# A change to a kernel

A Trainium2 kernel in raw Bass. Each change is traced through the code before it is run; then its result is given, and at the end why.

## The inputs

From the reference program:

~~~python
kernel_name = 'mk_xattn_ffn_d1_seqx_r4_4895b5'
~~~

The reference program's inputs, by name, type and shape:

~~~text
x: float32 [16, 112, 512]
ctx_2048: float32 [16, 375, 512]
mask_1xSxS2_ff0: float32 [1, 112, 375]
L0_xattn_Wq: float32 [512, 2048]
L0_xattn_bq: float32 [2048]
L0_xattn_Wk: float32 [512, 512]
L0_xattn_bk: float32 [512]
L0_xattn_Wv: float32 [512, 512]
L0_xattn_bv: float32 [512]
L0_xattn_Wo: float32 [2048, 512]
L0_xattn_qn_w: float32 [128]
L0_xattn_kn_w: float32 [128]
L0_ffn_router_w: float32 [512, 8]
L0_ffn_gate_w: float32 [8, 512, 512]
L0_ffn_up_w: float32 [8, 512, 512]
L0_ffn_down_w: float32 [8, 512, 512]
L0_ffn_shared_gate_w: float32 [512, 512]
L0_ffn_shared_up_w: float32 [512, 512]
L0_ffn_shared_down_w: float32 [512, 512]
~~~

## The kernel

This version passes the check below. Parts that the changes do not touch are left out, as marked.

~~~python
from contextlib import ExitStack
import numpy as np
import concourse.bass as bass
from concourse import mybir
F32 = mybir.dt.float32
F32R = mybir.dt.float32r
BF16 = mybir.dt.bfloat16
I32 = mybir.dt.int32
U32 = mybir.dt.uint32
ALU = mybir.AluOpType
ACT = mybir.ActivationFunctionType
AX_X = mybir.AxisListType.X
B, S, H = 16, 112, 512
SE = 375
NH, NKV, HD = 16, 4, 128
G = NH // NKV
KC = H // 128
KT = 3
TK = SE // KT
SE_EVEN = SE + SE % 2
LN_EPS, RMS_EPS = 1e-5, 1e-6
TOK = B * S
NT = TOK // 128
F = 512
# ... lines 25 to 31 stand in the diff
def held_at(e):
    return (e + HELD_FIRST) % E
def wait(eng, sem, value):
    if not isinstance(value, int) or value > 0:
        eng.wait_ge(sem, value)
def wait_apart(eng, passed, sem, value):
    eng.wait_ge(sem, value)
    eng.sem_inc(passed, 1)
def xattn_ffn_kernel(nc, x, ctxT, mask, wq, bq_rows, wk, bk_rows, wv, bv_cols, qn_col, kn_col, wo,
                     router, expert_w, shared_w, out):
    with ExitStack() as outer:
        def sb(name, shape, dt=F32, into=outer):
            return into.enter_context(nc.sbuf_tensor(name, shape, dt))
        def psum(name, shape, dt=F32):
            return outer.enter_context(nc.psum_tensor(name, shape, dt))
        def sem(name):
            return outer.enter_context(nc.semaphore(name))
# ... lines 49 to 51 left out
        a_small = ExitStack()
        bk_sb = sb("bk_sb", [TK, NKV * HD], F32, a_small)
        squares = sb("squares", [128, G * HD], BF16, a_small)
        a_small.close()
        router_sb = sb("router_sb", [128, KC, E])
        below = sb("below", [128, 128], BF16)
        ones = sb("ones", [128, 128], BF16)
        iota_e = sb("iota_e", [128, NT, E])
        slot_row = sb("slot_row", [128, SLOTS])
        chosen_b = sb("chosen_b", [128, NT, E], BF16)
        seen_b = sb("seen_b", [128, NT + 1, E], BF16)
        logits = sb("logits", [128, NT, E])
        best = sb("best", [128, NT])
        spare = sb("spare", [128, NT, E])
        lowest_at = sb("lowest_at", [128, NT])
        count_i = sb("count_i", [128, 3, E], I32)
        padded = sb("padded", [128, E])
        start = sb("start", [128, E + 1])
# ... lines 70 to 76 left out
        c_phase = ExitStack()
        expert_sb = sb("expert_sb", [128, E, 3, KC, F], F32, c_phase)
        block_in = sb("block_in", [128, H], F32, c_phase)
        blockT = sb("blockT", [128, KC, 128], F32, c_phase)
        emid_sb = sb("emid_sb", [128, F], F32, c_phase)
        emidT = sb("emidT", [128, FC, 128], F32, c_phase)
        y_out = sb("y_out", [128, H], F32, c_phase)
        c_phase.close()
        d_phase = ExitStack()
        gathered = sb("gathered", [128, NT, H], F32, d_phase)
        base = sb("base", [128, NT, H], F32, d_phase)
        d_phase.close()
        wq_part = [sb(f"wq_{n}", [128, KC, NH * HD], F32R) for n in ("hi", "lo")]
        wide_part = wq_part
        a_phase = ExitStack()
        def a_sb(name, shape, dt=F32):
# ... lines 93 to 108 stand in the diff
        v_part = [[a_sb(f"v_{n}{p}", [TK, KT, NKV * HD], F32R) for n in ("hi", "lo")] for p in range(2)]
        qT_part = [a_sb(f"qT_{n}", [128, G * S], F32R) for n in ("hi", "lo")]
        o_sb = a_sb("o_sb", [128, G * S])
        with ExitStack() as early:
            stage = [sb(f"stage{i}", [128, PIECE], F32, early) for i in range(2)]
        probs = a_sb("probs", [S, G, SE])
# ... lines 115 to 135 stand in the diff
        mT_part = [sb(f"mT_{n}", [128, FC, 128], F32R, b2_phase) for n in ("hi", "lo")]
        mid_sb = sb("mid_sb", [128, F], F32, b2_phase)
        gate_sb = sb("gate_sb", [128, F], F32, b2_phase)
        b2_phase.close()
        b_phase.close()
        attended = nc.dram_tensor("attended", [128, NH, TOK], F32, kind="Internal").ap()
        h_dram = nc.dram_tensor("h_rows", [TOK, H], F32, kind="Internal").ap()
        xs_dram = nc.dram_tensor("xs_rows", [SLOTS * 128, H], F32, kind="Internal").ap()
        x2_dram = nc.dram_tensor("x2_rows", [TOK, H], F32, kind="Internal").ap()
        y_dram = nc.dram_tensor("y_rows", [SLOTS * 128, H], F32, kind="Internal").ap()
        bn, mv, ln_var, ln_rs = small[0:S, 0:6], small[0:S, 6:8], small[0:S, 8:9], small[0:S, 9:10]
        bn128, mv128, ln_var128, ln_rs128 = small[:, 0:6], small[:, 6:8], small[:, 8:9], small[:, 9:10]
        q_ss, q_ms, q_rs = (small[0:S, 12 + 4 * i:16 + 4 * i] for i in range(3))
        k_ss, k_ms, k_rs = (small[0:TK, 24 + 4 * i:28 + 4 * i] for i in range(3))
        top, neg_top, total, inv_total = (small[0:S, 36 + 4 * i:40 + 4 * i] for i in range(4))
# ... lines 151 to 156 left out
        stage_loaded = [sem(f"stage_loaded{i}") for i in range(2)]
        consts_loaded, mask_loaded, ctx_loaded, x_loaded, o_stored = (
            sem(n) for n in ("consts_loaded", "mask_loaded", "ctx_loaded", "x_loaded", "o_stored"))
        w_hi, w_lo, made = sem("w_hi"), sem("w_lo"), sem("made")
        key_padded = sem("key_padded")
        ident_zeroed, ident_made, qws_made = sem("ident_zeroed"), sem("ident_made"), sem("qws_made")
        ctx_hi, ctx_lo = sem("ctx_hi"), sem("ctx_lo")
        ln_stats, ln_step, ln_rsqrt, x_normed, x_turned, xT_hi, xT_lo = (
            sem(n) for n in ("ln_stats", "ln_step", "ln_rsqrt", "x_normed", "x_turned", "xT_hi", "xT_lo"))
        q_proj, q_biased, q_squared, q_mean, q_rsqrt, q_normed, q_turned, qT_hi, qT_lo = (
            sem(n) for n in ("q_proj", "q_biased", "q_squared", "q_mean", "q_rsqrt", "q_normed", "q_turned", "qT_hi", "qT_lo"))
        k_proj, k_biased, k_squared, k_mean, k_rsqrt, k_normed, k_turned, kT_hi, kT_lo = (
            sem(n) for n in ("k_proj", "k_biased", "k_squared", "k_mean", "k_rsqrt", "k_normed", "k_turned", "kT_hi", "kT_lo"))
        v_proj, v_hi, v_lo = sem("v_proj"), sem("v_hi"), sem("v_lo")
        scored, masked, negated, exped, inverted, p_normed, p_turned, pT_hi, pT_lo, pv_done, o_made = (
            sem(n) for n in ("scored", "masked", "negated", "exped", "inverted", "p_normed", "p_turned",
# ... lines 173 to 179 stand in the diff
        tables, score_made, counted, plan, placed, owners, zeroed, rows_zeroed, shared_hi, shared_lo = (
            sem(n) for n in ("tables", "score_made", "counted", "plan", "placed", "owners", "zeroed", "rows_zeroed",
                             "shared_hi", "shared_lo"))
        h2_turned, hT_hi, hT_lo, gated, upped, silued, mid_made, mid_turned, mT_hi, mT_lo, shared_out, shared_added = (
            sem(n) for n in ("h2_turned", "hT_hi", "hT_lo", "gated", "upped", "silued", "mid_made", "mid_turned",
                             "mT_hi", "mT_lo", "shared_out", "shared_added"))
        xs_made = sem("xs_made")
        e_turned, eT_copied, e_gated, e_upped, e_silued, e_mid, e_mid_turned, e_midT, e_down, y_made = (
            sem(n) for n in ("e_turned", "eT_copied", "e_gated", "e_upped", "e_silued", "e_mid",
                             "e_mid_turned", "e_midT", "e_down", "y_made"))
# ... lines 190 to 199 stand in the diff
        pieces = [(wk_part, None, wk), (wv_part, None, wv)] + [(wq_part, c, wq) for c in range(KC)]
        K_PIECE, V_PIECE, Q_PIECE = 1, 2, len(pieces)
        V_TILE = {0: 0, 1: 1, 3: 2}
        V_BEFORE = {0: 0, 1: 1, 2: 2, 3: 2}
# ... lines 204 to 214 left out
        def run(eng, slot, tail):
            for g in range(NKV):
                slot(-1, 1, g, False, True)
            for b in range(2):
                for g in range(NKV):
                    slot(b, b % 2, g, True, True)
            with eng.Fori(1, B // 2 - 1) as pair:
                for p in range(2):
                    for g in range(NKV):
                        slot(2 * pair + p, p, g, True, True)
            for b in range(B - 2, B):
                for g in range(NKV):
                    slot(b, b % 2, g, True, b < B - 1)
            tail()
        def steps(eng, n, step):
# ... lines 230 to 232 left out
            with eng.Fori(1, pairs) as pair:
# ... lines 234 to 237 left out
        def through(i, p, each=16):
            return (each // 2) * (i - p) + each
        def column(t, i):
            return t[:, bass.ds(i, 1)]
        def layer(t, i):
# ... lines 243 to 261 stand in the diff
                    sp.wait_ge(at_lo, i + 1)
                    sp.dma_start(at_raw[:], attended[:, :, bass.ds((i + 1) * 128, 128)]).then_inc(at_loaded, 16)
                if not first:
                    store_h(i - 1, 1 - p)
            def store_h(i, p):
# ... lines 267 to 274 stand in the diff
                             shared_w[n].rearrange("(c p) n -> p c n", p=128)).then_inc(shared_loaded[n], 16)
# ... lines 276 to 294 stand in the diff
                    load_block(sp, j + 1)
                if not first:
                    store_y(j - 1)
            def store_y(j):
                sp.wait_ge(y_made, j + 1)
                sp.dma_start(rows(y_dram, j), y_out[:]).then_inc(y_stored, 16)
# ... lines 301 to 317 stand in the diff
            pool.wait_ge(pv_done, 4 * B)
            make_tables(pool)
            def rsqrt(i, p, first, last):
                pool.wait_ge(b_var, i + 1)
# ... lines 322 to 324 left out
            pool.wait_ge(rows_zeroed, 16)
            def scatter(i, p, first, last):
                wait_apart(pool, pool_passed, xs_made, i + 1)
# ... lines 328 to 333 stand in the diff
                nc.gpsimd.indirect_dma_start(out=gathered[:, i, :], out_offset=None, in_=y_dram[:, :],
                                             in_offset=bass.IndirectOffsetOnAxis(ap=place_i[:, i:i + 1], axis=0)).then_inc(rows_gathered[i // GATHERS], 16)
        def make_tables(pool):
            nc.gpsimd.memset(zeros[:], 0.0).then_inc(zeroed, 1)
            nc.gpsimd.memset(ones[:], 1.0).then_inc(tables, 1)
            nc.gpsimd.memset(below[:], 1.0).then_inc(tables, 1)
            nc.gpsimd.memset(seen_b[:], 0.0).then_inc(tables, 1)
            nc.gpsimd.iota(iota_e[:], pattern=[[0, NT], [1, E]], base=0, channel_multiplier=0, allow_small_or_imprecise_dtypes=True).then_inc(tables, 1)
            nc.gpsimd.iota(slot_row[:], pattern=[[128, SLOTS]], base=0, channel_multiplier=0, allow_small_or_imprecise_dtypes=True).then_inc(tables, 1)
            pool.wait_ge(tables, 5)
# ... lines 344 to 358 stand in the diff
                nc.scalar.copy(hT_f[:].rearrange("p c n -> p (c n)"), turn_ps[:]).then_inc(hT_copied, 1)
            steps(act, NT, tile)
            copy_hT(NT - 1)
            for n in range(3):
                act.wait_ge(shared_loaded[n], 16)
                act.wait_ge(projected, NT)
                nc.scalar.copy(wide_part[0][:, n, :], shared_raw[n][:]).then_inc(shared_hi, 1)
            def hT_high(i):
# ... lines 367 to 372 stand in the diff
                act.wait_ge(gated, i + 1)
                wait(act, mid_made, i)
                nc.scalar.activation(gate_sb[:], score_ps[0][:], ACT.Silu).then_inc(silued, 1)
                if not last:
                    hT_high(i + 1)
# ... lines 378 to 383 stand in the diff
            block_turned(0)
            def block(j, p, first, last):
                act.wait_ge(e_gated, j + 1)
                wait(act, e_mid_turned, j)
                nc.scalar.activation(emid_sb[:], score_ps[0][:], ACT.Silu).then_inc(e_silued, 1)
                if not last:
                    block_turned(j + 1)
                act.wait_ge(e_mid_turned, j + 1)
# ... lines 392 to 406 stand in the diff
                dve.wait_ge(projected, i + 1)
                dve.wait_ge(xin_loaded, 16 * (i + 1))
                nc.vector.tensor_tensor(x1[p][:], score_ps[p][:], x_in[:], ALU.add).then_inc(x_added, 1)
                dve.wait_ge(x_added, i + 1)
                nc.vector.bn_stats(bn128, x1[p][:]).then_inc(b_step, 1)
# ... lines 412 to 416 left out
                if not first:
                    wait(dve, h_stored[p], through(i - 2, p))
                    wait(dve, h_turned, i - 1)
                nc.vector.tensor_scalar(layer(acc, i), x1[p][:], 1.0, None, ALU.mult).then_inc(acc_made, 1)
                nc.vector.tensor_scalar(h_out[p][:], x1[p][:], mv128[:, 0:1], ln_rs128, ALU.subtract, ALU.mult).then_inc(h_made, 1)
            steps(dve, NT, tile)
            def hT_low(i):
                dve.wait_ge(hT_hi, i + 1)
                nc.vector.tensor_tensor(hT_part[1][:].rearrange("p c n -> p (c n)"), turn_ps[:],
                                        hT_part[0][:].rearrange("p c n -> p (c n)").bitcast(F32), ALU.subtract).then_inc(hT_lo, 1)
            def shared_low(n):
                dve.wait_ge(shared_hi, n + 1)
                nc.vector.tensor_tensor(wide_part[1][:, n, :], shared_raw[n][:], wide_part[0][:, n, :].bitcast(F32),
                                        ALU.subtract).then_inc(shared_lo, 1)
# ... lines 431 to 438 stand in the diff
                dve.wait_ge(shared_out, i + 1)
                nc.vector.tensor_tensor(layer(acc, i), o_ps[:], layer(acc, i), ALU.add).then_inc(shared_added, 1)
            def shared(i, p, first, last):
                dve.wait_ge(placed, 1)
                dve.wait_ge(h_loaded[p], through(i, p))
                if not first:
                    wait(dve, xs_stored[p], through(i - 2, p))
# ... lines 446 to 453 left out
                if not first:
                    add_shared(i - 1)
                dve.wait_ge(mT_hi, i + 1)
                nc.vector.tensor_tensor(mT_part[1][:].rearrange("p c n -> p (c n)"), pT_ps[0][:],
                                        mT_part[0][:].rearrange("p c n -> p (c n)").bitcast(F32), ALU.subtract).then_inc(mT_lo, 1)
# ... lines 459 to 464 left out
            def block(j, p, first, last):
# ... lines 466 to 468 left out
                if not first:
# ... lines 470 to 472 left out
            dve.wait_ge(base_loaded, 16)
# ... lines 474 to 476 left out
        def make_plan(dve):
# ... lines 478 to 482 left out
            def over_experts(t):
                return t.rearrange("p (t a) -> p t a", a=1).broadcast_to([128, NT, E])
            def over_tiles(t):
                return t.rearrange("p (a e) -> p a e", a=1).broadcast_to([128, NT, E])
            dve.wait_ge(routed, NT)
            done(nc.vector.tensor_copy(logits[:].rearrange("p t e -> p (t e)"), k_ps[:, 0:NT * E]))
# ... lines 489 to 491 left out
            done(nc.vector.scalar_tensor_tensor(out=spare[:], in0=spare[:], scalar=float(E), in1=iota_e[:], op0=ALU.mult, op1=ALU.add))
# ... lines 493 to 496 left out
            nc.vector.sem_inc(chosen_made, 1)
            dve.wait_ge(ranked, 1)
            done(nc.vector.tensor_scalar(spare[:, 0, :], o_ps[:, NT * E:(NT + 1) * E], 127.0, None, ALU.add))
# ... lines 500 to 504 left out
            for e in range(E):
                done(nc.vector.tensor_tensor(start[:, e + 1:e + 2], start[:, e:e + 1], padded[:, e:e + 1], ALU.add))
            done(nc.vector.tensor_tensor(spare[:], o_ps[:, 0:NT * E].rearrange("p (t e) -> p t e", t=NT), over_tiles(start[:, 0:E]), ALU.add))
# ... lines 508 to 511 left out
            for e in range(1, E):
                done(nc.vector.scalar_tensor_tensor(out=owner[:, e % 2, :], in0=slot_row[:], scalar=start[:, e:e + 1], in1=owner[:, (e - 1) % 2, :],
                                                    op0=ALU.is_ge, op1=ALU.add))
            done(nc.vector.tensor_copy(owner_i[:], owner[:, (E - 1) % 2, :]))
            done(nc.vector.tensor_scalar(held_i[:], owner_i[:], HELD_FIRST, None, ALU.add))
            done(nc.vector.tensor_single_scalar(held_i[:], held_i[:], E - 1, ALU.bitwise_and))
# ... lines 518 to 525 stand in the diff
                    wait(pe, x_added, i - 1)
                for h in range(NH):
                    ins = products(pe, score_ps[p][:], [a[:, h, :] for a in at_part[p]],
                                   [w[:, h // 4, (h % 4) * H:(h % 4 + 1) * H] for w in wide_part], h == 0, h == NH - 1)
                ins.then_inc(projected, 1)
                if not first:
                    route(i - 1, 1 - p)
            def route(i, p):
                pe.wait_ge(h_made, i + 1)
                wait(pe, hT_copied, i)
                for c in range(KC):
# ... lines 537 to 542 stand in the diff
            steps(pe, NT, tile)
            route(NT - 1, (NT - 1) % 2)
            def rank():
                pe.wait_ge(chosen_made, 1)
                nc.tensor.matmul(o_ps[:, 0:NT * E], below[:], chosen_b[:].rearrange("p t e -> p (t e)"), start=True, stop=False)
                nc.tensor.matmul(o_ps[:, 0:NT * E], ones[:], seen_b[:, 0:NT, :].rearrange("p t e -> p (t e)"), start=False, stop=True)
                nc.tensor.matmul(o_ps[:, NT * E:(NT + 1) * E], ones[:], seen_b[:, NT, :], start=True, stop=True).then_inc(ranked, 1)
            def turn_h(i, p):
                pe.wait_ge(h_loaded[p], through(i, p))
                wait(pe, hT_lo, i)
                for c in range(KC):
# ... lines 554 to 556 left out
            pe.wait_ge(shared_lo, 2)
            def weights(n):
                return [w[:, n, :].rearrange("p (c n) -> p c n", c=KC) for w in wide_part]
            def shared_down(i):
                pe.wait_ge(mT_lo, i + 1)
                wait(pe, shared_added, i)
                if isinstance(i, int) and i == 0:
                    pe.wait_ge(shared_lo, 3)
# ... lines 565 to 567 left out
                ins.then_inc(shared_out, 1)
            def shared(i, p, first, last):
                pe.wait_ge(hT_lo, i + 1)
                wait(pe, mid_made, i)
                for n, done in ((0, gated), (1, upped)):
                    for c in range(KC):
                        ins = products(pe, score_ps[n][:], [t[:, c, :] for t in hT_part], [w[:, c, :] for w in weights(n)],
                                       c == 0, c == KC - 1)
                    ins.then_inc(done, 1)
                if first:
# ... lines 578 to 580 left out
                if not first:
# ... lines 582 to 597 left out
            def down(j, held):
                pe.wait_ge(e_midT, j + 1)
                if isinstance(j, int) and j == 0:
                    pe.wait_ge(shared_added, NT)
# ... lines 602 to 605 left out
            def block(j, p, first, last):
                owner_now = pe.value_load(owner_i[0:1, bass.ds(j, 1)], min_val=0, max_val=E - 1)
                held = pe.value_load(held_i[0:1, bass.ds(j, 1)], min_val=0, max_val=E - 1)
                pe.wait_ge(experts_held, owner_now + 1)
                pe.wait_ge(eT_copied, j + 1)
                wait(pe, e_mid, j)
                for n, done in ((0, e_gated), (1, e_upped)):
                    for c in range(KC):
                        ins = nc.tensor.matmul(score_ps[n][:], blockT[:, c, :], expert_sb[:, bass.ds(held, 1), n, c, :].rearrange("p a n -> p (a n)"), start=(c == 0), stop=(c == KC - 1))
# ... lines 615 to 617 left out
                if not first:
                    held_before = pe.value_load(held_i[0:1, bass.ds(j - 1, 1)], min_val=0, max_val=E - 1)
# ... lines 620 to 625 left out
            down(SLOTS - 1, pe.value_load(held_i[0:1, SLOTS - 1:SLOTS], min_val=0, max_val=E - 1))
        block = outer.enter_context(nc.Block())
        @block.sync
        def _(sp):
            sp.dma_start(ctx_raw[:], ctxT[0]).then_inc(ctx_loaded, 16)
            for j in range(len(pieces)):
                if j >= 2:
                    sp.wait_ge(w_lo, j - 1)
                dst = stage[j % 2][:] if pieces[j][1] is not None else stage[j % 2][:].rearrange("p (c n) -> p c n", c=KC)
                sp.dma_start(dst, piece_source(j)).then_inc(stage_loaded[j % 2], 16)
                if j == 1:
                    sp.dma_start(x_sb[:], x[0]).then_inc(x_loaded, 16)
# ... lines 638 to 640 left out
            def store(b, g, s):
                sp.wait_ge(o_made, s + 1)
                sp.dma_start(attended[:, g * G:(g + 1) * G, bass.ds(b * S, S)],
                             o_sb[:].rearrange("p (h n) -> p h n", h=G)).then_inc(o_stored, 16)
            def load(dst, src, b, to):
                at = src[b] if isinstance(b, int) else src[bass.ds(b, 1)].rearrange(
                    "a p n -> (a p) n" if len(src.shape) == 3 else "a p c n -> p (a c) n")
                sp.dma_start(dst, at).then_inc(to, 16)
            def slot(b, p, g, attend, ahead):
                s = 4 * b + g
                if attend and not (isinstance(s, int) and s == 0):
                    store(b if g else b - 1, (g - 1) % NKV, s - 1)
                if g == 3:
                    if not isinstance(b, int) or b + 2 < B:
                        sp.wait_ge(x_turned, b + 2)
                        load(x_sb[:], x, b + 2, x_loaded)
# ... lines 657 to 662 stand in the diff
            run(sp, slot, tail)
            later_sp(sp)
        @block.gpsimd
        def _(pool):
            nc.gpsimd.memset(minus_half[:], -0.5).then_inc(made, 1)
            for p in range(2):
                for part in kT_part[p]:
                    nc.gpsimd.memset(part[:, :, SE:SE_EVEN].bitcast(F32), 0.0).then_inc(key_padded, 1)
# ... lines 671 to 675 left out
            def split_ctx(c):
                pool.wait_ge(ctx_hi, c + 1)
                nc.gpsimd.tensor_tensor(ctx_part[1][:], ctx_raw[:], ctx_part[0][:].bitcast(F32), ALU.subtract).then_inc(ctx_lo, 1)
            split_ctx(0)
            def slot(b, p, g, attend, ahead):
                s1, b1 = 4 * b + g + 1, b + 1
                if (g == 3 and ahead) or (g < 3 and attend):
                    pool.wait_ge(q_mean, s1 + 1)
                    nc.gpsimd.tensor_tensor(q_rs, q_ms, minus_half[0:S, :], ALU.pow).then_inc(q_rsqrt, 1)
# ... lines 685 to 687 left out
                if ahead and g == 0:
                    pool.wait_ge(ln_stats, b1 + 1)
                    nc.gpsimd.tensor_tensor(ln_rs, ln_var, minus_half[0:S, 0:1], ALU.pow).then_inc(ln_rsqrt, 1)
                if g == 3 and (not isinstance(b, int) or b + 2 < B):
                    split_ctx(b + 2)
            run(pool, slot, lambda: None)
            later_pool(pool)
        @block.scalar
        def _(act):
            for j in range(len(pieces)):
                act.wait_ge(stage_loaded[j % 2], 16 * (j // 2 + 1))
                nc.scalar.copy(piece_part(j, 0), stage[j % 2][:]).then_inc(w_hi, 1)
            def square(source, sums, rows, done, count, other, other_count):
                wait(act, done, count - 1)
                wait(act, other, other_count)
                for h in range(G):
                    at = slice(h * HD, (h + 1) * HD)
                    last = nc.scalar.activation(squares[0:rows, at], source[:, at], ACT.Square, accum_out=sums[:, h:h + 1])
                last.then_inc(done, 1)
            def slot(b, p, g, attend, ahead):
                s, s1, b1 = 4 * b + g, 4 * b + g + 1, b + 1
                next_q = (g == 3 and ahead) or (g < 3 and attend)
                if attend:
                    act.wait_ge(negated, s + 1)
# ... lines 712 to 717 stand in the diff
                    at = slice((g - 1) * TK, g * TK)
                    nc.scalar.activation(kT_part[1 - p][0][:, :, at], turn_ps[:, 0:NKV * TK].rearrange("p (h n) -> p h n", h=NKV),
                                         ACT.Copy, scale=kw_sb[:, 0:1]).then_inc(kT_hi, 1)
                if next_q:
                    act.wait_ge(q_biased, s1 + 1)
                    square(q_sb, q_ss, S, q_squared, s1 + 1, k_squared, 3 * b1 + g * ahead)
# ... lines 724 to 726 left out
                if g == 0:
                    attended(attend, s, g)
                if ahead and g in V_TILE:
                    t = V_TILE[g]
                    act.wait_ge(v_proj, 3 * b1 + t + 1)
                    nc.scalar.copy(v_part[1 - p][0][:, t, :], qv_ps[0:TK, :]).then_inc(v_hi, 1)
                if ahead and g == 2:
                    act.wait_ge(x_turned, b1 + 1)
                    nc.scalar.copy(xT_part[0][:].rearrange("p c n -> p (c n)"), turn_ps[:, 0:KC * S]).then_inc(xT_hi, 1)
                if g > 0:
                    attended(attend, s, g)
                if next_q:
                    act.wait_ge(q_turned, s1 + 1)
                    nc.scalar.activation(qT_part[0][:], turn_ps[:, 0:G * S], ACT.Copy, scale=qws[:, 0:1]).then_inc(qT_hi, 1)
                if attend:
                    for t in range(KT):
                        act.wait_ge(p_turned, 3 * s + t + 1)
                        nc.scalar.copy(pT_part[0][:, t, :], pT_ps[(3 * g + t) % 2][0:TK, 0:G * S]).then_inc(pT_hi, 1)
            def attended(attend, s, g):
                if attend and not (isinstance(s, int) and s == 0):
                    out_of(s - 1, (g - 1) % NKV)
            def out_of(s, g):
# ... lines 749 to 755 stand in the diff
            def split_ctx(c):
                dve.wait_ge(ctx_loaded, 16 * (c + 1))
                wait(dve, v_proj, 3 * c)
                nc.vector.tensor_copy(ctx_part[0][:], ctx_raw[:]).then_inc(ctx_hi, 1)
            split_ctx(0)
            for j in range(len(pieces)):
                dve.wait_ge(w_hi, j + 1)
                nc.vector.tensor_tensor(piece_part(j, 1), stage[j % 2][:], piece_part(j, 0).bitcast(F32), ALU.subtract).then_inc(w_lo, 1)
            dve.wait_ge(consts_loaded, 16 * 5)
            dve.wait_ge(mask_loaded, 16)
            nc.vector.tensor_scalar(qws[:], qw_sb[:], HD ** -0.5, None, ALU.mult).then_inc(qws_made, 1)
            dve.wait_ge(qws_made, 1)
            def scaled(rows, scales, done):
                for h in range(G):
                    at = slice(h * HD, (h + 1) * HD)
                    last = nc.vector.tensor_scalar(rows[:, at], rows[:, at], scales[:, h:h + 1], None, ALU.mult)
                last.then_inc(done, 1)
            def slot(b, p, g, attend, ahead):
                s, s1, b1 = 4 * b + g, 4 * b + g + 1, b + 1
                next_q = (g == 3 and ahead) or (g < 3 and attend)
                if attend:
                    for h in range(G):
                        wait_apart(dve, dve_passed, scored, 4 * s + h + 1)
                        nc.vector.tensor_tensor_reduce(probs[:, h, :], score_ps[h % 2][0:S, 0:SE], mask_sb[:], 1.0, LOWEST,
# ... lines 780 to 785 stand in the diff
                    at = slice((g - 1) * TK, g * TK)
                    nc.vector.scalar_tensor_tensor(out=kT_part[1 - p][1][:, :, at], in0=turn_ps[:, 0:NKV * TK].rearrange("p (h n) -> p h n", h=NKV),
                                                   scalar=kw_sb[:, 0:1], in1=kT_part[1 - p][0][:, :, at].bitcast(F32),
                                                   op0=ALU.mult, op1=ALU.subtract).then_inc(kT_lo, 1)
                if next_q:
                    dve.wait_ge(q_proj, s1 + 1)
                    gq = (g + 1) % NKV
                    nc.vector.tensor_tensor(q_sb[:], qv_ps[0:S, :], bq_sb[:, gq * G * HD:(gq + 1) * G * HD], ALU.add).then_inc(q_biased, 1)
# ... lines 794 to 800 left out
                if next_q:
                    dve.wait_ge(q_squared, s1 + 1)
                    nc.vector.tensor_scalar(q_ms, q_ss, 1.0 / HD, RMS_EPS, ALU.mult, ALU.add).then_inc(q_mean, 1)
                if ahead and g < 3:
# ... lines 805 to 807 left out
                    nc.vector.tensor_scalar(k_ms, k_ss, 1.0 / HD, RMS_EPS, ALU.mult, ALU.add).then_inc(k_mean, 1)
                if ahead and g == 0:
                    dve.wait_ge(x_loaded, 16 * (b1 + 1))
                    nc.vector.bn_stats(bn, x_sb[:]).then_inc(ln_step, 1)
# ... lines 812 to 815 left out
                if ahead and g == 1:
                    dve.wait_ge(ln_rsqrt, b1 + 1)
                    nc.vector.tensor_scalar(x_sb[:], x_sb[:], mv[:, 0:1], ln_rs, ALU.subtract, ALU.mult).then_inc(x_normed, 1)
# ... lines 819 to 821 left out
                if ahead and g in V_TILE:
                    t = V_TILE[g]
                    dve.wait_ge(v_hi, 3 * b1 + t + 1)
                    nc.vector.tensor_tensor(v_part[1 - p][1][:, t, :], qv_ps[0:TK, :], v_part[1 - p][0][:, t, :].bitcast(F32),
                                            ALU.subtract).then_inc(v_lo, 1)
                if g == 3 and (not isinstance(b, int) or b + 2 < B):
                    split_ctx(b + 2)
                if ahead and g == 2:
                    dve.wait_ge(xT_hi, b1 + 1)
                    nc.vector.tensor_tensor(xT_part[1][:].rearrange("p c n -> p (c n)"), turn_ps[:, 0:KC * S],
                                            xT_part[0][:].rearrange("p c n -> p (c n)").bitcast(F32), ALU.subtract).then_inc(xT_lo, 1)
# ... lines 833 to 835 left out
                if next_q:
                    dve.wait_ge(qT_hi, s1 + 1)
                    nc.vector.scalar_tensor_tensor(out=qT_part[1][:], in0=turn_ps[:, 0:G * S], scalar=qws[:, 0:1],
                                                   in1=qT_part[0][:].bitcast(F32), op0=ALU.mult, op1=ALU.subtract).then_inc(qT_lo, 1)
                if attend:
                    for t in range(KT):
# ... lines 842 to 848 stand in the diff
            pe.wait_ge(ident_made, 1)
            pe.wait_ge(key_padded, 4)
            def pv(b, s, g, p):
# ... lines 852 to 854 left out
                for t in range(KT):
                    v = [v_part[p][i][:, t, g * HD:(g + 1) * HD] for i in range(2)]
                    pT = [pT_part[i][:, t, :] for i in range(2)]
                    last = products(pe, o_ps[:, 0:G * S], v, pT, t == 0, t == KT - 1)
                last.then_inc(pv_done, 1)
            def slot(b, p, g, attend, ahead):
                s, s1, b1 = 4 * b + g, 4 * b + g + 1, b + 1
                next_q = (g == 3 and ahead) or (g < 3 and attend)
                if attend:
# ... lines 864 to 866 left out
                    for h in range(G):
                        wait(pe, masked, 4 * s + h - 1)
                        products(pe, score_ps[h % 2][0:S, 0:SE_EVEN], [q[:, h * S:(h + 1) * S] for q in qT_part],
                                 [k[:, g, :] for k in kT_part[p]], True, True).then_inc(scored, 1)
                if ahead and g > 0:
# ... lines 872 to 875 left out
                    for h in range(NKV):
                        last = nc.tensor.transpose(turn_ps[:, h * TK:(h + 1) * TK], k_sb[:, h * HD:(h + 1) * HD], ident[0:TK, 0:TK])
                    last.then_inc(k_turned, 1)
                if next_q:
                    pe.wait_ge(xT_lo, b1 + 1 if g == 3 else b + 1)
                    wait(pe, v_lo, 3 * b1 + V_BEFORE[g] if ahead else 3 * b1)
                    if isinstance(b, int) and b < 0:
                        pe.wait_ge(w_lo, Q_PIECE)
                    gq = (g + 1) % NKV
                    for c in range(KC):
                        last = products(pe, qv_ps[0:S, :], [xT[:, c, :] for xT in xT_part],
                                        [w[:, c, gq * G * HD:(gq + 1) * G * HD] for w in wq_part], c == 0, c == KC - 1)
                    last.then_inc(q_proj, 1)
                if ahead and g < 3:
                    pe.wait_ge(ctx_lo, b1 + 1)
                    if isinstance(b, int) and b < 0:
                        pe.wait_ge(w_lo, K_PIECE)
                    wait(pe, k_biased, 3 * b1 + g)
                    for c in range(KC):
                        last = products(pe, k_ps[0:TK, :], [a[:, c, g * TK:(g + 1) * TK] for a in ctx_part],
                                        [w[:, c, :] for w in wk_part], c == 0, c == KC - 1)
# ... lines 897 to 899 left out
                if ahead and g in V_TILE:
# ... lines 901 to 904 left out
                    wait(pe, q_biased, s1 + 1)
# ... lines 906 to 908 left out
                    last.then_inc(v_proj, 1)
# ... lines 910 to 971 left out
~~~

## The check

Each version is built for the chip and then run in the instruction-level simulator with its race detector on. The run must end, and the outputs must be finite and agree with the reference within bounds. A version can fail by a data race, a semaphore race, a deadlock, NaN or inf, wrong values, a read of memory that it has not written, or a refusal by the build. The simulator fills memory that was never written with NaN and refuses most reads of bytes that still belong to an earlier tile.

## Change 1, to the kernel above

~~~diff
--- before.py
+++ after.py
@@ -25,7 +25,7 @@
 FC = F // 128
 E = 8
 SLOTS = (TOK - E) // 128 + E
-HELD_FIRST, EARLY = 3, 1
+HELD_FIRST, EARLY = 3, 3
 GATHERS = 4
 PIECE = 2048
 LOWEST = -3.0e38
@@ -93,16 +93,16 @@
             return sb(name, shape, dt, a_phase)
         wk_part = [a_sb(f"wk_{n}", [128, KC, NKV * HD], F32R) for n in ("hi", "lo")]
         wv_part = [a_sb(f"wv_{n}", [128, KC, NKV * HD], F32R) for n in ("hi", "lo")]
+        ctx_raw = a_sb("ctx_raw", [128, KC, SE])
+        ctx_part = [a_sb(f"ctx_{n}", [128, KC, SE], F32R) for n in ("hi", "lo")]
+        x_sb = a_sb("x_sb", [S, H])
+        xT_part = [a_sb(f"xT_{n}", [128, KC, S], F32R) for n in ("hi", "lo")]
         bq_sb = a_sb("bq_sb", [S, NH * HD])
         bv_sb = a_sb("bv_sb", [128, NKV])
         qw_sb = a_sb("qw_sb", [128, 1])
         kw_sb = a_sb("kw_sb", [128, 1])
         qws = a_sb("qws", [128, 1])
         mask_sb = a_sb("mask_sb", [S, SE])
-        ctx_raw = a_sb("ctx_raw", [128, KC, SE])
-        ctx_part = [a_sb(f"ctx_{n}", [128, KC, SE], F32R) for n in ("hi", "lo")]
-        x_sb = a_sb("x_sb", [S, H])
-        xT_part = [a_sb(f"xT_{n}", [128, KC, S], F32R) for n in ("hi", "lo")]
         q_sb = a_sb("q_sb", [S, G * HD])
         k_sb = a_sb("k_sb", [TK, NKV * HD])
         kT_part = [[a_sb(f"kT_{n}{p}", [128, NKV, SE_EVEN], F32R) for n in ("hi", "lo")] for p in range(2)]
@@ -115,21 +115,24 @@
         pT_part = [a_sb(f"pT_{n}", [TK, KT, G * S], F32R) for n in ("hi", "lo")]
         a_phase.close()
         b_phase = ExitStack()
-        x_in = sb("x_in", [128, H], F32, b_phase)
-        x1 = [sb(f"x1_{p}", [128, H], F32, b_phase) for p in range(2)]
-        hT_f = sb("hT_f", [128, KC, 128], F32, b_phase)
-        assert HELD_FIRST * 3 * KC * F * 4 == 2 * KC * NH * HD * 4 + 4 * H * 4
-        early_experts = sb("early_experts", [128, EARLY, 3, KC, F], F32, b_phase)
+        b1_early = ExitStack()
+        wo_stage = [sb(f"wo_stage{i}", [128, PIECE], F32, b1_early) for i in range(4)]
+        at_raw = sb("at_raw", [128, NH, 128], F32, b1_early)
+        at_part = [[sb(f"at_{n}{p}", [128, NH, 128], F32R, b1_early) for n in ("hi", "lo")] for p in range(2)]
+        b1_early.close()
+        sb("before_experts", [128, HELD_FIRST * 3 * KC * F - 2 * KC * NH * HD], F32, b_phase)
+        sb("first_expert", [128, 3, KC, F], F32, b_phase)
+        shared_raw = [sb(f"shared_raw{i}", [128, PIECE], F32, b_phase) for i in range(3)]
+        sb("third_expert", [128, 3, KC, F], F32, b_phase)
         acc = sb("acc", [128, NT, H], F32, b_phase)
         b1_phase = ExitStack()
-        wo_stage = [sb(f"wo_stage{i}", [128, PIECE], F32, b1_phase) for i in range(2)]
-        at_raw = sb("at_raw", [128, NH, 128], F32, b1_phase)
-        at_part = [[sb(f"at_{n}{p}", [128, NH, 128], F32R, b1_phase) for n in ("hi", "lo")] for p in range(2)]
         zeros = sb("zeros", [128, H], F32, b1_phase)
+        x_in = sb("x_in", [128, H], F32, b1_phase)
+        x1 = [sb(f"x1_{p}", [128, H], F32, b1_phase) for p in range(2)]
         h_out = [sb(f"h_out{p}", [128, H], F32, b1_phase) for p in range(2)]
+        hT_f = sb("hT_f", [128, KC, 128], F32, b1_phase)
         b1_phase.close()
         b2_phase = ExitStack()
-        shared_raw = [sb(f"shared_raw{i}", [128, PIECE], F32, b2_phase) for i in range(3)]
         h_in = [sb(f"h_in{p}", [128, H], F32, b2_phase) for p in range(2)]
         xs_out = [sb(f"xs_out{p}", [128, H], F32, b2_phase) for p in range(2)]
         hT_part = [sb(f"hT_{n}", [128, KC, 128], F32R, b2_phase) for n in ("hi", "lo")]
@@ -173,7 +176,7 @@
                              "pT_hi", "pT_lo", "pv_done", "o_made"))
         b_consts, wo_hi, wo_lo, at_loaded, at_hi, at_lo, xin_loaded, projected, x_added = (
             sem(n) for n in ("b_consts", "wo_hi", "wo_lo", "at_loaded", "at_hi", "at_lo", "xin_loaded", "projected", "x_added"))
-        wo_loaded = [sem(f"wo_loaded{i}") for i in range(2)]
+        wo_loaded = [sem(f"wo_loaded{i}") for i in range(4)]
         b_step, b_var, b_rsqrt, h_made, h_turned, hT_copied, routed, best_found, ranked = (
             sem(n) for n in ("b_step", "b_var", "b_rsqrt", "h_made", "h_turned", "hT_copied", "routed",
                              "best_found", "ranked"))
@@ -190,10 +193,11 @@
         h_loaded, h_stored, xs_stored = (
             [sem(f"{n}{p}") for p in range(2)] for n in ("h_loaded", "h_stored", "xs_stored"))
         block_loaded, y_stored = sem("block_loaded"), sem("y_stored")
+        expert_loaded = [sem(f"expert_loaded{i}") for i in range(3)]
         rows_gathered = [sem(f"rows_gathered{i}") for i in range(-(-NT // GATHERS))]
         shared_loaded = [sem(f"shared_loaded{i}") for i in range(3)]
-        x2_stored, base_loaded, out_stored, expert_loaded, experts_held, chosen_made = (
-            sem(n) for n in ("x2_stored", "base_loaded", "out_stored", "expert_loaded", "experts_held", "chosen_made"))
+        x2_stored, base_loaded, out_stored, experts_held, chosen_made = (
+            sem(n) for n in ("x2_stored", "base_loaded", "out_stored", "experts_held", "chosen_made"))
         dve_passed, pool_passed = sem("dve_passed"), sem("pool_passed")
         acc_made = sem("acc_made")
         now_copied, final_made = sem("now_copied"), sem("final_made")
@@ -243,19 +247,25 @@
             return t[:, bass.ds(i, 1), :].rearrange("p a n -> p (a n)")
         def rows(t, i):
             return t[bass.ds(i * 128, 128), :]
+        def wo_high(act, pieces_now):
+            act.wait_ge(q_proj, 4 * B)
+            for c in pieces_now:
+                act.wait_ge(wo_loaded[c], 16)
+                nc.scalar.copy(wide_part[0][:, c, :], wo_stage[c][:]).then_inc(wo_hi, 1)
+        def wo_low(dve, pieces_now):
+            for c in pieces_now:
+                dve.wait_ge(wo_hi, c + 1)
+                nc.vector.tensor_tensor(wide_part[1][:, c, :], wo_stage[c][:], wide_part[0][:, c, :].bitcast(F32),
+                                        ALU.subtract).then_inc(wo_lo, 1)
         def later_sp(sp):
-            for c in range(4):
-                if c >= 2:
-                    sp.wait_ge(wo_lo, c - 1)
-                sp.dma_start(wo_stage[c % 2][:].rearrange("p (h n) -> p h n", h=4),
-                             wo.rearrange("(h p) n -> p h n", p=128)[:, 4 * c:4 * c + 4, :]).then_inc(wo_loaded[c % 2], 16)
-                if c == 0:
-                    sp.dma_start(at_raw[:], attended[:, :, 0:128]).then_inc(at_loaded, 16)
             sp.wait_ge(zeroed, 1)
             sp.dma_start(xs_dram.rearrange("(s p) n -> p s n", p=128),
                          zeros[:].rearrange("p (s n) -> p s n", s=1).broadcast_to([128, SLOTS, H])).then_inc(rows_zeroed, 16)
             sp.dma_start(router_sb[:], router.rearrange("(c p) e -> p c e", p=128)).then_inc(b_consts, 16)
             def load_tile(i, p, first, last):
+                if isinstance(i, int) and i == 1:
+                    sp.wait_ge(wo_lo, 4)
+                    load_expert(sp, 0)
                 wait(sp, x_added, i)
                 sp.dma_start(x_in[:], rows(x.rearrange("b s h -> (b s) h"), i)).then_inc(xin_loaded, 16)
                 if not last:
@@ -267,8 +277,6 @@
                 sp.wait_ge(h_made, i + 1)
                 sp.dma_start(rows(h_dram, i), h_out[p][:]).then_inc(h_stored[p], 16)
             steps(sp, NT, load_tile)
-            load_experts(sp, 0, EARLY)
-            sp.wait_ge(at_lo, NT)
             sp.wait_ge(projected, NT)
             for n in range(3):
                 sp.dma_start(shared_raw[n][:].rearrange("p (c n) -> p c n", c=KC),
@@ -276,19 +284,22 @@
             store_h(NT - 1, (NT - 1) % 2)
             for p in range(2):
                 sp.wait_ge(h_stored[p], 8 * NT)
+            def store_x2(i):
+                sp.wait_ge(shared_added, i + 1)
+                sp.dma_start(rows(x2_dram, i), layer(acc, i)).then_inc(x2_stored, 16)
             def load_h(i, p, first, last):
                 if not first:
                     wait(sp, h2_turned, i - 1)
                     wait(sp, xs_made, i - 1)
                 sp.dma_start(h_in[p][:], rows(h_dram, i)).then_inc(h_loaded[p], 16)
+                if not (isinstance(i, int) and i < 2):
+                    store_x2(i - 2)
             steps(sp, NT, load_h)
-            sp.wait_ge(shared_added, NT)
-            sp.dma_start(x2_dram.rearrange("(t p) n -> p t n", p=128), acc[:]).then_inc(x2_stored, 16)
+            for i in range(NT - 2, NT):
+                store_x2(i)
             for p in range(2):
                 sp.wait_ge(xs_stored[p], 8 * NT)
             load_block(sp, 0)
-            sp.wait_ge(x2_stored, 16)
-            load_experts(sp, EARLY, E)
             def block(j, p, first, last):
                 if not last:
                     sp.wait_ge(e_turned, j + 1)
@@ -301,17 +312,15 @@
             steps(sp, SLOTS, block)
             store_y(SLOTS - 1)
             sp.wait_ge(e_down, SLOTS)
+            sp.wait_ge(x2_stored, 16 * NT)
             sp.dma_start(base[:], x2_dram.rearrange("(t p) n -> p t n", p=128)).then_inc(base_loaded, 16)
             for i in range(NT):
                 sp.wait_ge(final_made, i + 1)
                 sp.dma_start(rows(out.rearrange("b s h -> (b s) h"), i), gathered[:, i, :]).then_inc(out_stored, 16)
             sp.wait_ge(out_stored, 16 * NT)
-        def load_experts(sp, first, end):
-            for e in range(first, end):
-                for n in range(3):
-                    sp.dma_start(expert_sb[:, held_at(e), n], expert_w[n][e].rearrange("(c p) n -> p c n", p=128)).then_inc(expert_loaded, 16)
-                sp.wait_ge(expert_loaded, 48 * (e + 1))
-                sp.sem_inc(experts_held, 1)
+        def load_expert(eng, e):
+            for n in range(3):
+                eng.dma_start(expert_sb[:, held_at(e), n], expert_w[n][e].rearrange("(c p) n -> p c n", p=128)).then_inc(expert_loaded[e % 3], 16)
         def load_block(sp, j):
             sp.dma_start(block_in[:], rows(xs_dram, j)).then_inc(block_loaded, 16)
         def later_pool(pool):
@@ -328,6 +337,9 @@
                 nc.gpsimd.indirect_dma_start(out=xs_dram[:, :], out_offset=bass.IndirectOffsetOnAxis(ap=place_now[p][:, 0:1], axis=0),
                                              in_=xs_out[p][:], in_offset=None).then_inc(xs_stored[p], 16)
             steps(pool, NT, scatter)
+            for e in range(E):
+                pool.wait_ge(expert_loaded[e % 3], 48 * (e // 3 + 1))
+                pool.sem_inc(experts_held, 1)
             pool.wait_ge(e_down, SLOTS)
             pool.wait_ge(y_stored, 16 * SLOTS)
             for i in range(NT):
@@ -344,15 +356,13 @@
             nc.gpsimd.affine_select(out=below[:], in_=below[:], compare_op=ALU.is_gt, fill=0.0, base=0,
                                     pattern=[[1, 128]], channel_multiplier=-1).then_inc(tables, 1)
         def later_act(act):
-            for c in range(4):
-                act.wait_ge(wo_loaded[c % 2], 16 * (c // 2 + 1))
-                nc.scalar.copy(wide_part[0][:, c, :], wo_stage[c % 2][:]).then_inc(wo_hi, 1)
+            def high(i, p):
+                act.wait_ge(at_loaded, 16 * (i + 1))
+                nc.scalar.copy(at_part[p][0][:], at_raw[:]).then_inc(at_hi, 1)
             def tile(i, p, first, last):
-                act.wait_ge(at_loaded, 16 * (i + 1))
                 if not first:
                     wait(act, projected, i - 1)
-                nc.scalar.copy(at_part[p][0][:], at_raw[:]).then_inc(at_hi, 1)
-                if not first:
+                    high(i, p)
                     copy_hT(i - 1)
             def copy_hT(i):
                 act.wait_ge(h_turned, i + 1)
@@ -367,6 +377,9 @@
                 act.wait_ge(h2_turned, i + 1)
                 nc.scalar.copy(hT_part[0][:].rearrange("p c n -> p (c n)"), turn_ps[:]).then_inc(hT_hi, 1)
             hT_high(0)
+            act.wait_ge(shared_lo, 3)
+            for e in range(1, EARLY):
+                load_expert(act, e)
             act.wait_ge(best_found, 1)
             nc.scalar.activation(score[:], best[:], ACT.Sigmoid).then_inc(score_made, 1)
             def shared(i, p, first, last):
@@ -378,6 +391,12 @@
                 act.wait_ge(mid_turned, i + 1)
                 nc.scalar.copy(mT_part[0][:].rearrange("p c n -> p (c n)"), pT_ps[0][:]).then_inc(mT_hi, 1)
             steps(act, NT, shared)
+            act.wait_ge(x2_stored, 16 * NT)
+            for p in range(2):
+                act.wait_ge(xs_stored[p], 8 * NT)
+            for e in range(EARLY, E):
+                act.wait_ge(experts_held, e - EARLY + 1)
+                load_expert(act, e)
             def block_turned(j):
                 act.wait_ge(e_turned, j + 1)
                 nc.scalar.copy(blockT[:].rearrange("p c n -> p (c n)"), turn_ps[:]).then_inc(eT_copied, 1)
@@ -392,15 +411,9 @@
                 nc.scalar.copy(emidT[:].rearrange("p c n -> p (c n)"), pT_ps[0][:]).then_inc(e_midT, 1)
             steps(act, SLOTS, block)
         def later_dve(dve):
-            for c in range(4):
-                dve.wait_ge(wo_hi, c + 1)
-                nc.vector.tensor_tensor(wide_part[1][:, c, :], wo_stage[c % 2][:], wide_part[0][:, c, :].bitcast(F32),
-                                        ALU.subtract).then_inc(wo_lo, 1)
             def low(i, p):
                 dve.wait_ge(at_hi, i + 1)
                 nc.vector.tensor_tensor(at_part[p][1][:], at_raw[:], at_part[p][0][:].bitcast(F32), ALU.subtract).then_inc(at_lo, 1)
-            low(0, 0)
-            dve.wait_ge(tables, 6)
             def tile(i, p, first, last):
                 if not last:
                     low(i + 1, 1 - p)
@@ -431,8 +444,9 @@
             shared_low(0)
             shared_low(1)
             hT_low(0)
+            shared_low(2)
+            dve.wait_ge(tables, 6)
             make_plan(dve)
-            shared_low(2)
             dve.wait_ge(placed, 1)
             dve.wait_ge(score_made, 1)
             def add_shared(i):
@@ -518,8 +532,6 @@
             nc.vector.sem_inc(owners, 1)
         def later_pe(pe):
             pe.wait_ge(wo_lo, 4)
-            pe.wait_ge(b_consts, 16)
-            pe.wait_ge(tables, 6)
             def tile(i, p, first, last):
                 pe.wait_ge(at_lo, i + 1)
                 if not first:
@@ -537,6 +549,8 @@
                     ins = nc.tensor.transpose(turn_ps[:, c * 128:(c + 1) * 128], h_out[p][:, c * 128:(c + 1) * 128], ident[:])
                 ins.then_inc(h_turned, 1)
                 pe.wait_ge(hT_copied, i + 1)
+                if isinstance(i, int) and i == 0:
+                    pe.wait_ge(b_consts, 16)
                 for c in range(KC):
                     ins = nc.tensor.matmul(k_ps[:, bass.ds(i * E, E)], hT_f[:, c, :], router_sb[:, c, :], start=(c == 0), stop=(c == KC - 1))
                 ins.then_inc(routed, 1)
@@ -657,6 +671,15 @@
                 if g == 0 and (not isinstance(b, int) or b + 2 < B):
                     sp.wait_ge(ctx_lo, b + 2)
                     load(ctx_raw[:], ctxT, b + 2, ctx_loaded)
+                if isinstance(b, int) and b == B - 1 and g == 0:
+                    sp.wait_ge(v_proj, 3 * B)
+                    for c in range(4):
+                        sp.dma_start(wo_stage[c][:].rearrange("p (h n) -> p h n", h=4),
+                                     wo.rearrange("(h p) n -> p h n", p=128)[:, 4 * c:4 * c + 4, :]).then_inc(wo_loaded[c], 16)
+                if isinstance(b, int) and b == B - 1 and g == 3:
+                    sp.wait_ge(q_biased, 4 * B)
+                    sp.wait_ge(o_stored, 16 * (4 * B - 2))
+                    sp.dma_start(at_raw[:], attended[:, :, 0:128]).then_inc(at_loaded, 16)
             def tail():
                 store(B - 1, NKV - 1, 4 * B - 1)
                 sp.wait_ge(o_stored, 16 * 4 * B)
@@ -712,6 +735,8 @@
                     for h in range(G):
                         nc.scalar.activation(probs[:, h, :], probs[:, h, :], ACT.Exp, bias=neg_top[:, h:h + 1],
                                              accum_out=total[:, h:h + 1]).then_inc(exped, 1)
+                if isinstance(b, int) and b == B - 1 and g == 3:
+                    wo_high(act, (0, 1))
                 if ahead and g > 0:
                     n = 3 * b1 + g
                     act.wait_ge(k_turned, n)
@@ -749,7 +774,12 @@
                 act.wait_ge(pv_done, s + 1)
                 wait(act, o_stored, 16 * s)
                 nc.scalar.activation(o_sb[:], o_ps[:, 0:G * S], ACT.Identity, bias=bv_sb[:, g:g + 1]).then_inc(o_made, 1)
-            run(act, slot, lambda: out_of(4 * B - 1, NKV - 1))
+            def tail():
+                act.wait_ge(at_loaded, 16)
+                nc.scalar.copy(at_part[0][0][:], at_raw[:]).then_inc(at_hi, 1)
+                wo_high(act, (2, 3))
+                out_of(4 * B - 1, NKV - 1)
+            run(act, slot, tail)
             later_act(act)
         @block.vector
         def _(dve):
@@ -780,6 +810,8 @@
                                                        ALU.add, ALU.max, top[:, h:h + 1]).then_inc(masked, 1)
                     dve.wait_ge(masked, 4 * s + 4)
                     nc.vector.tensor_scalar(neg_top, top, -1.0, None, ALU.mult).then_inc(negated, 1)
+                if isinstance(b, int) and b == B - 1 and g == 3:
+                    wo_low(dve, (0, 1))
                 if ahead and g > 0:
                     n = 3 * b1 + g
                     dve.wait_ge(kT_hi, n)
@@ -842,7 +874,11 @@
                         dve.wait_ge(pT_hi, 3 * s + t + 1)
                         nc.vector.tensor_tensor(pT_part[1][:, t, :], pT_ps[(3 * g + t) % 2][0:TK, 0:G * S],
                                                 pT_part[0][:, t, :].bitcast(F32), ALU.subtract).then_inc(pT_lo, 1)
-            run(dve, slot, lambda: None)
+            def tail():
+                dve.wait_ge(at_hi, 1)
+                nc.vector.tensor_tensor(at_part[0][1][:], at_raw[:], at_part[0][0][:].bitcast(F32), ALU.subtract).then_inc(at_lo, 1)
+                wo_low(dve, (2, 3))
+            run(dve, slot, tail)
             later_dve(dve)
         @block.tensor
         def _(pe):
~~~

### Trace

1. Hunks in order.
   - EARLY goes from 1 to 3.
   - `ctx_raw`, `ctx_part`, `x_sb`, `xT_part` move ahead of `bq_sb`.
   - The b-phase is laid out anew: `b1_early`, `before_experts`, `first_expert`, `shared_raw`, `third_expert`, `acc`. `x_in`, `x1`, `hT_f` join `zeros` and `h_out` in b1, and b2 now begins with `h_in`.
   - `wo_loaded` becomes four semaphores and `expert_loaded` three.
   - wo and attended tile 0 load, split and subtract inside the last attention slots and tails.
   - Expert 0 loads on SP, 1 and 2 on ACT after `shared_lo`, 3 to 7 on ACT after the shared phase. Pool raises `experts_held`.
   - x2 is stored per tile.
   - The `b_consts` and `tables` waits move, and `shared_low(2)` comes before the plan.

2. Layout, in bytes from the start of `expert_sb`, which is also the start of `wq_part`.
   - `wq_part` is 2*4*2048*4 = 65536 and one expert is 24576. `before_experts` is (18432-16384)*4 = 8192, so it ends at 73728, which is slot 3.
   - `first_expert` runs to 98304, `shared_raw` to 122880 (slot 4), `third_expert` to 147456 (slot 5), `acc` (14*2048) to 176128.
   - b1: `zeros` 176128–178176, `x_in` to 180224, `x1` to 184320, `h_out` to 188416, `hT_f` to 190464.
   - b2: `h_in0` 176128–178176, `h_in1` to 180224, `xs_out` to 184320, and so on to about 196608.
   - `wo_stage` is 65536–98304, `at_raw` to 106496, `at_part[0]` to 122880, `at_part[1]` to 139264.
   - Everything stays within the old expert extent, so space is no issue.

3. May `wo_stage` overwrite `wk_part`/`wv_part` (exactly 65536–98304)? SP has `sp.wait_ge(v_proj, 3 * B)`. The last V product is in slot B-2, g=3, after every K product on PE. The Trainium skill's TensorE page says matmuls complete in program order, so the reads are over. Closed.

4. May `at_raw` overwrite `ctx_raw` and part of ctx hi? SP waits `q_biased` 64. The q count is 1 + 15*4 + 3 = 64, and the last Q product follows all ctx products. The wait `o_stored` 16*62 is already met when store 62 is issued, because `out_of` waits 16*s before o_sb is rewritten. Tokens 0–127 come from batches 0 and 1, stored long before. `at_part[0]` lo reaches `x_sb`, `xT_part` and the head of `bq_sb`; their last reads precede `q_biased` 64. Closed.

5. Do the tails deadlock? ACT in slot g=3 needs `wo_loaded[0..1]`, issued at g=0. ACT's tail needs `at_loaded`, which needs `o_made` 63, raised by `out_of(62)` in the slot before it. DVE's tail needs `at_hi` 1, then `wo_hi` 3 and 4, both from ACT's tail. `wide_part` writes wait for `q_proj` 64, directly or through `wo_hi`. Nothing circles.

6. `at_part[1]` covers `bv_sb`, mask, `q_sb`, `k_sb` and some of kT. `high(1,1)` waits `at_loaded` 32. SP issues that load only after the tail's `o_stored` 16*64, hence after the last `out_of`. Safe.

7. Expert 0 lands on `wo_stage[1..3]`; `sp.wait_ge(wo_lo, 4)` precedes it. `shared_raw` lands on `at_raw` and `at_part[0]`; `projected` NT implies each `at_lo`, so the dropped wait costs nothing. Experts 1 and 2 follow `shared_lo` 3 and `projected` NT. Experts 3 and 4 cover acc and b2, and ACT waits `x2_stored` 16*14 and both `xs_stored`; 5 to 7 cover `wide_part`, whose last product precedes `shared_added` 14. Each expert semaphore is reused only after `experts_held` e-2: expert 3 after 1, expert 7 after 5. These counts hold.

8. Moved waits: PE's `rank` waits `chosen_made`, which DVE raises after `tables` 6. `route(0)` waits `b_consts` before the first use of `router_sb`. DVE's `shared_low(2)` needs `shared_hi` 3, which ACT issues before `hT_high(0)`. `store_x2(i-2)` follows the load of h tile i; DVE adds tile i-2 during its trip i-1, needing no later h load. All close.

9. Does `zeros` survive until its reader is done? Pool writes it after `pv_done` 64, over v_part that PE has finished with. SP then issues `sp.dma_start(xs_dram..., zeros[:]...broadcast_to([128, SLOTS, H])).then_inc(rows_zeroed, 16)`. The only printed wait on that is Pool's `pool.wait_ge(rows_zeroed, 16)`, ahead of the scatters.
   The later writer is `sp.dma_start(h_in[p][:], rows(h_dram, i))` at i=0, p=0, into 176128–178176: exactly the bytes of `zeros`. Before the change b2 opened with 24576 bytes of `shared_raw`, and `zeros` sat 57344 bytes past acc, beyond b2's 45056 bytes, so the two never met.

10. Is that pair ordered some other way? SP's waits before `load_h(0)` are `zeroed`, `wo_lo`, `x_added`, `at_lo`, `h_made`, `projected`, `h_stored`. The first is raised before the zero DMA. The rest descend from wo, router, x and attended loads; `b_rsqrt` comes from Pool's rsqrt steps, defined before its `rows_zeroed` wait. Nothing carries the completion of the zero DMA to SP. `xs_made` and `xs_stored` come after h_in is loaded.
   Being on one SP queue is the remaining candidate. The Trainium skill's DMA page says two DMAs through one engine are not ordered and names the completion semaphore as the ordering a kernel has. It does grant that a later completed descriptor implies an earlier one finished reading on the same ring, so a detector counting queue order might let this write-after-read go. Notably, the earlier code waited `x2_stored` on SP before overwriting acc, a same-queue case of just this kind.

11. Weighing: counts, layout and the early tail work close. The unclosed place is `h_in[0]` over `zeros`, with the zero DMA's completion unobserved on SP. In time the zero DMA probably ends long before, so values would come out right; the fault would show as an unordered pair of accesses. The forecast is a data race, tempered by the chance that same-queue order is accepted.

Verdict before the run: it fails with a data race (chance of passing: 36 in 100).

### Result

The version passed the check.

## Why change 1 passed

A near version failed with a data race:

~~~text
RaceCondition: Single-core race (core 0)
WRITE(expert_sb) without proper synchronization with prior op READ(wo_stage2) which is DVE instruction #2027, but this WRITE is only synchronized with DVE instructions through #2025. The current op is SDMA packets on HWDGE queue of SP (qSPDynamicHW) engines 0,1,2,3,4,5,6,7,8,9,10,11,12,13,14,15 (#116 on engine 0).
Prior Instruction I-3404 : DVE TensorTensor wait:S[wo_hi]>=3 out=[dt.float32r@wq_lo_set+4096:[[8192, 128], [1, 2048]]] in=[dt.float32@wo_stage2_set:[[2048, 128], [1, 2048]], dt.float32@wq_hi_set+4096:[[8192, 128], [1, 2048]]] op=AluOpType.subtract  update:S[wo_lo]++1
[cut]
~~~

From that version to this one:

~~~diff
--- before.py
+++ after.py
@@ -264,4 +264,7 @@
             sp.dma_start(router_sb[:], router.rearrange("(c p) e -> p c e", p=128)).then_inc(b_consts, 16)
             def load_tile(i, p, first, last):
+                if isinstance(i, int) and i == 1:
+                    sp.wait_ge(wo_lo, 4)
+                    load_expert(sp, 0)
                 wait(sp, x_added, i)
                 sp.dma_start(x_in[:], rows(x.rearrange("b s h -> (b s) h"), i)).then_inc(xin_loaded, 16)
@@ -274,5 +277,4 @@
                 sp.wait_ge(h_made, i + 1)
                 sp.dma_start(rows(h_dram, i), h_out[p][:]).then_inc(h_stored[p], 16)
-            load_expert(sp, 0)
             steps(sp, NT, load_tile)
             sp.wait_ge(projected, NT)
@@ -391,5 +393,6 @@
             steps(act, NT, shared)
             act.wait_ge(x2_stored, 16 * NT)
-            act.wait_ge(shared_out, NT)
+            for p in range(2):
+                act.wait_ge(xs_stored[p], 8 * NT)
             for e in range(EARLY, E):
                 act.wait_ge(experts_held, e - EARLY + 1)
~~~

The place where the near version broke is expert 0. `held_at(0)` is slot 3, bytes 73728–98304, exactly `wo_stage[1]` to `wo_stage[3]`. ACT reads those stages through `wo_hi`; DVE reads them last, in `wo_low`, ending with `wo_lo` 4. The line that holds is `sp.wait_ge(wo_lo, 4)` directly before `load_expert(sp, 0)`, in trip 1 of `load_tile`.

The near version issued `load_expert(sp, 0)` before `steps(sp, NT, load_tile)`. The SP waits printed before that point do not include any on `wo_lo`. Its message matches: a `WRITE(expert_sb)` from the SP queue is unordered with the DVE `TensorTensor` that waits `wo_hi` >= 3 and reads `wo_stage2`.

The rule comes from the message: a DMA write that reuses bytes which compute instructions have read needs synchronization with the last such reader on each engine.

The version also replaces `shared_out` by both `xs_stored` waits before expert 3. Expert 4 fills slot 7, bytes 172032–196608, which holds `xs_out` at 180224–184320, and the scatters read it until `xs_stored`. What the old wait would have done there is not run.

Reuse of `zeros` by `h_in[0]` is covered by SP's `h_stored[p]` waits before `load_h`.

On a chip. No chip run of this version is shown, and a pass in the simulator leaves that open.

The trace in hindsight. Step 10 went wrong: "Nothing carries the completion of the zero DMA to SP." It listed `h_stored` and passed it over as descending from other loads, without checking what its completion implies. SP issues the zero DMA before every h store, and `sp.wait_ge(h_stored[p], 8 * NT)` demands 112, seven stores of 16, for each p before `load_h(0)`.

The Trainium skill's DMA page says a semaphore increment lands only after every earlier write from that SDMA engine. Both transfers have 128 rows outermost, so by that page's rule each uses all 16 engines. The stores' full counts therefore imply that the zero DMA has written, and so has read `zeros`. Which ordering the checker credited is not shown.

The second paragraph of step 10 cited the page's warning on unordered DMAs, but no completion wait was missing. Step 7 did close expert 0 with the right line. The byte overlap in step 9 is real, but step 11 repeated the false step when it called the zero DMA's completion "unobserved on SP", and the passing version does not have the race forecast there.

To carry over. When a layout change makes a DMA overwrite staging bytes, find the last reader on each engine and the wait that covers it. For an earlier DMA on the same queue, check whether a later DMA's full completion count, on the same SDMA engines, is already awaited.
